# A change to a kernel

A Trainium2 kernel in raw Bass. Each change is traced through the code before it is run; then its result is given, and at the end why.

## The inputs

From the reference program:

~~~python
kernel_name = 'mk_decoder_preln_d1_seqx_r4_682b52'
~~~

The reference program's inputs, by name, type and shape:

~~~text
x: float32 [8, 512, 256]
ctx_1024: float32 [8, 64, 256]
mask_BxSxS2_if1: int32 [8, 512, 64]
L0_attn_w_qkv: float32 [768, 256]
L0_attn_w_out: float32 [256, 256]
L0_xattn_Wq: float32 [256, 256]
L0_xattn_bq: float32 [256]
L0_xattn_Wk: float32 [256, 256]
L0_xattn_bk: float32 [256]
L0_xattn_Wv: float32 [256, 256]
L0_xattn_bv: float32 [256]
L0_xattn_Wo: float32 [256, 256]
L0_xattn_bo: float32 [256]
L0_ffn_Wqkv: float32 [768, 256]
L0_ffn_bqkv: float32 [768]
L0_ffn_Wo: float32 [256, 256]
L0_ffn_bo: float32 [256]
L0_ffn_g1: float32 [256]
L0_ffn_be1: float32 [256]
L0_ffn_g2: float32 [256]
L0_ffn_be2: float32 [256]
L0_ffn_Wg: float32 [8, 256]
L0_ffn_W1: float32 [8, 256, 1024]
L0_ffn_b1: float32 [8, 1024]
L0_ffn_W2: float32 [8, 1024, 256]
L0_ffn_b2: float32 [8, 256]
~~~

## The kernel

This version passes the check below. Parts that the changes do not touch are left out, as marked.

~~~python
from contextlib import ExitStack
from itertools import islice
import concourse.bass as bass
from concourse import mybir
F32 = mybir.dt.float32
BF16 = mybir.dt.bfloat16
I32 = mybir.dt.int32
U32 = mybir.dt.uint32
ALU = mybir.AluOpType
ACT = mybir.ActivationFunctionType
AX = mybir.AxisListType
P = 128
B, S, D = 8, 512, 256
KD = D // P
TILES = S // P
HEADS, HD = 16, 16
WINDOW, PREFIX = 128, 16
CTX = 64
PAIRS = HEADS // 2
# ... lines 20 to 22 left out
STACKS = ((0, 0, 3), (3, 1, 2), (5, 2, 1))
EPS = 1e-5
QK_SCALE = HD ** -0.5
GROUP = 4
GROUPS = HEADS // GROUP
# ... lines 28 to 33 left out
        self.sem = ctx.enter_context(nc.semaphore(name))
        self.per, self.ahead = per, ahead
    def count(self, n, k):
        return n * self.per + (k + self.ahead)
# ... lines 38 to 41 left out
def wait_apart(eng, passed, sem, value):
    eng.wait_ge(sem, value)
    eng.sem_inc(passed.sem, 1)
# ... lines 45 to 55 left out
def layernorm_apply(nc, dve, x, out, moments, rstd, sig_rstd, sig_done, n):
    dve.wait_ge(sig_rstd.sem, sig_rstd.count(n, 1))
    for c in range(TILES):
        nc.vector.tensor_scalar(out[:, c, :], x[:, c, :], moments[:, c, 0:1], rstd[:, c:c + 1],
# ... lines 60 to 75 stand in the diff
HALF_FILLS = len(WINDOW_ORDER) // 2
WINDOW_ORDER[-2:-2] = [(2, 8), (3, 8)]
PROJECTIONS = ("q0", "k0", "q1", "k1")
def attention_program(nc, t, mem, later_loads):
    ctx = ExitStack()
    with ctx:
# ... lines 82 to 99 left out
        w_o2 = sb("w_o2", [P, KD, D])
# ... lines 101 to 129 left out
        shiftT = sb("shiftT", [P, S], BF16)
        shift2, shiftT2 = shift, shiftT
# ... lines 132 to 138 left out
        oT2 = sb("oT2", [P, KD, S])
        xT2 = oT2
        x1 = sb("x1", [P, TILES, D])
# ... lines 142 to 144 left out
        ctxT = sb("ctxT", [P, KD, 2, CTX])
        k2_parts = sb("k2_parts", [P, 3, KD, CTX], BF16)
        k2_rest = sb("k2_rest", [P, KD, CTX])
        k2_rows = sb("k2_rows", [SHIFT_ROWS, HEADS, CTX], BF16)
        v2 = sb("v2", [P, D])
# ... lines 150 to 187 left out
        max_free = signal("max_free", SCORE_MAX, 2 + EARLY_MAX - CROSS_MAX)
# ... lines 189 to 194 left out
        shift2_ready = cross_signal("shift2_ready", 1)
        shiftT2_ready = cross_signal("shiftT2_ready", 1)
        exp_full = signal("exp_full", CROSS_EXP + WINDOW_EXP, -CROSS_EXP)
        exp_done = signal("exp_done", CROSS_EXP + WINDOW_EXP, 2 - CROSS_EXP)
        probs_used = signal("probs_used", CROSS_SUMS + WINDOW_SUMS, 2 - CROSS_SUMS)
        sums_ready = signal("sums_ready", GROUPS)
# ... lines 201 to 204 left out
        oT2_ready = cross_signal("oT2_ready", KD)
        ctxT_ready = signal("ctxT_ready", 1)
        k2_hi = signal("k2_hi", KD)
        k2_left = signal("k2_left", KD)
        k2_mid = signal("k2_mid", 1)
        k2_lo = signal("k2_lo", 1)
        k2_stored = signal("k2_stored", 16 * 3 * KD)
        k2_loaded = signal("k2_loaded", 16 * len(STACKS))
        v2_biased = signal("v2_biased", 1)
        v2_ready = signal("v2_ready", 1)
        mask_ready = cross_signal("mask_ready", 1)
# ... lines 216 to 223 left out
        x1b_ready = cross_signal("x1b_ready", 1)
        x2_ready = cross_signal("x2_ready", 2)
# ... lines 226 to 228 left out
        sp_passed = signal("waits_passed_sync", 0)
# ... lines 230 to 241 left out
        def early_max(n, f):
            lacking = CROSS_MAX if isinstance(n, int) and n == -1 else 0
            return SCORE_MAX - EARLY_MAX + f + lacking
        def window_max(n, f):
# ... lines 246 to 254 stand in the diff
            return order, order.index(name)
        def work_claim(pe, n, name):
# ... lines 257 to 261 left out
            elif order is not FRONT_FILLS:
                pe.wait_ge(*released(n - 1, FILLS[j - 2]))
# ... lines 264 to 276 left out
        with nc.Block() as block:
            @block.sync
            def _(sp):
# ... lines 280 to 314 left out
                def split_front(n, tile):
                    heads = slice(8 * tile, 8 * tile + 8)
                    for part, sig in enumerate((part_hi, part_mid, part_lo)):
                        for side in range(2):
                            sp.wait_ge(sig.sem, sig.next(n, 2 * tile + side + 1))
# ... lines 320 to 326 stand in the diff
                def split_context_queries(n):
                    for tile in range(KD):
                        heads = slice(8 * tile, 8 * tile + 8)
                        for part, sig in enumerate((q2_hi, q2_mid, q2_lo)):
# ... lines 331 to 336 left out
                def stack_shift2(n):
                    sp.wait_ge(shiftT2_ready.sem, shiftT2_ready.count(n, 1))
                    for part in range(2):
                        sp.dma_start(q2_rows[SPLIT_ROWS + part:SPLIT_ROWS + part + 1, :, :],
                                     shiftT2[part * HEADS:(part + 1) * HEADS, :]).then_inc(shift2_stacked.sem, 16)
                def split_context_keys(n):
                    for part, (sig, count) in enumerate(((k2_hi, KD), (k2_mid, 1), (k2_lo, 1))):
# ... lines 344 to 349 stand in the diff
                    return src.rearrange("(c p) d -> p c d", p=P)
                def iteration(n, last):
                    first = isinstance(n, int) and n == 0
                    if not first:
# ... lines 354 to 356 left out
                    if not last:
                        sp.wait_ge(ln_done.sem, ln_done.count(n, TILES))
# ... lines 359 to 365 stand in the diff
                        sp.wait_ge(mask_ready.sem, mask_ready.count(n, 1))
                    sp.dma_start(mask_in[:, :, :], tiles_of(t["mask"][n])).then_inc(mask_loaded.sem, 16)
                    sp.wait_ge(shiftT_ready.sem, shiftT_ready.count(n, 1))
# ... lines 369 to 381 stand in the diff
                for tile in range(KD):
                    split_front(-1, tile)
# ... lines 384 to 393 left out
                sp.wait_ge(x2_stored.sem, x2_stored.count(B, 16))
            @block.gpsimd
            def _(pool):
# ... lines 397 to 412 left out
                def iteration(n, window=True, cross=True, last=False):
                    if cross:
                        layernorm_rstd(nc, pool, moments2, veps2, eps[:, :], half[:, :], rstd2, ln2_moments, ln2_veps, ln2_rstd, n)
                        pool.wait_ge(ln2_done.sem, ln2_done.count(n, TILES))
                        nc.gpsimd.tensor_tensor(x1[:, :, :], x1[:, :, :],
                                                b_o2[:, :].unsqueeze(1).broadcast_to([P, TILES, D]),
                                                ALU.add).then_inc(x1b_ready.sem, 1)
# ... lines 420 to 425 left out
                    if window:
                        pool.wait_ge(k2_mid.sem, k2_mid.count(n, 1))
# ... lines 428 to 443 left out
            def _(dve):
# ... lines 445 to 448 left out
                def split_rest(n, tiles):
                    for j in tiles:
                        ps = work_take(dve, n, PROJECTIONS[j])
                        dve.wait_ge(part_hi.sem, part_hi.next(n, j + 1))
                        nc.vector.scalar_tensor_tensor(rest[:, j, :], ps, QK_SCALE if j % 2 == 0 else 1.0, parts[:, 0, j, :],
                                                       ALU.mult, ALU.subtract).then_inc(part_rest.sem, 1)
# ... lines 455 to 459 left out
                def maximum(n, place, out_of, f):
                    dve.wait_ge(max_full.sem, max_full.count(n, place + 1))
                    out, src = out_of(f, ps_max[:, place % 2, :])
                    nc.vector.tensor_reduce(out, src, AX.X, ALU.max).then_inc(max_free.sem, 1)
# ... lines 464 to 466 left out
                def window_maxima(n, fills):
                    for f in fills:
                        if f >= EARLY_MAX:
                            maximum(n, window_max(n, f), window_fill, f)
                def context_maxima(n):
                    for f in range(CROSS_MAX):
                        maximum(n, cross_max(n, f), context_fill, f)
                    dve.wait_ge(max_free.sem, max_free.count(n, cross_max(n, CROSS_MAX)))
                    shift_parts(n, top2, shift2, shift2_hi, shift2_ready)
# ... lines 476 to 491 left out
                def normalise_heads(n, g):
                    ps = work_take(dve, n, f"s{g}").rearrange("p (c j w) -> p c j w", c=TILES, w=32)
                    k = g + 1 if g < GROUPS - 1 else 0
                    nc.vector.reciprocal(rsum[:, g % 2, :, :, :], ps[:, :, :, HD:HD + 1]).then_inc(sums_recip.sem, 1)
                    dve.wait_ge(sums_recip.sem, sums_recip.count(n, k))
                    cols = slice(GROUP * HD * g, GROUP * HD * (g + 1))
                    nc.vector.tensor_tensor(heads_out[:, :, cols].rearrange("p c (j w) -> p c j w", w=HD), ps[:, :, :, 0:HD],
# ... lines 499 to 505 stand in the diff
                                            ALU.mult).then_inc(oT2_ready.sem, 1)
                def residual(n, names, base, out, sig):
                    for i, name in enumerate(names):
                        ps = work_take(dve, n, name)
                        nc.vector.tensor_tensor(out[:, 2 * i:2 * i + 2, :], ps.rearrange("p (c d) -> p c d", c=2),
                                                base[:, 2 * i:2 * i + 2, :], ALU.add).then_inc(sig.sem, 1)
# ... lines 512 to 516 left out
                def context_key_rest(n):
                    ps = work_take(dve, n, "k2")
                    dve.wait_ge(k2_hi.sem, k2_hi.count(n, KD))
                    for tile in range(KD):
                        nc.vector.scalar_tensor_tensor(k2_rest[:, tile, :], ps[:, tile * CTX:(tile + 1) * CTX],
                                                       b_k2[:, tile:tile + 1], k2_parts[:, 0, tile, :],
                                                       ALU.add, ALU.subtract).then_inc(k2_left.sem, 1)
                def context_values(n):
                    ps = work_take(dve, n, "v2")
                    nc.vector.tensor_tensor(v2[:, :], ps[:, 0:D], b_v2[:, :], ALU.add).then_inc(v2_biased.sem, 1)
                    dve.wait_ge(v2_biased.sem, v2_biased.count(n, 1))
                    nc.vector.tensor_tensor(v2pair[:, :], v2[:, :], ctx_rows[:, :], ALU.mult).then_inc(v2_ready.sem, 1)
                def iteration(n, window=True, cross=True, last=False):
# ... lines 530 to 541 left out
                    if cross:
                        layernorm_apply(nc, dve, x1, xn2, moments2, rstd2, ln2_rstd, ln2_done, n)
                        dve.wait_ge(mask_loaded.sem, mask_loaded.count(n, 0))
                        nc.vector.tensor_scalar(mask_add[:, :, :, :],
                                                mask_in[:, :, :].unsqueeze(2).broadcast_to([P, TILES, 2, CTX]), 0, NEG_MASK,
                                                ALU.is_equal, ALU.mult).then_inc(mask_ready.sem, 1)
# ... lines 548 to 551 left out
                    if window:
                        window_maxima(n, range(BEFORE_Q0, BEFORE_Q1))
                    if cross:
                        context_query_rest(n, 1)
                    if window:
                        window_maxima(n, range(BEFORE_Q1, BEFORE_V1))
# ... lines 558 to 597 stand in the diff
                        if not last:
                            early_maxima(n, range(EARLY_BEFORE_S2, EARLY_MAX))
                dve.wait_ge(consts_set.sem, 7)
                dve.sem_inc(max_free.sem, 2)
# ... lines 602 to 611 left out
            def _(act):
                def copy_out(n, name, sig, pieces):
                    ps = work_take(act, n, name)
                    for out, src in pieces(ps):
                        nc.scalar.activation(out, src, ACT.Copy).then_inc(sig.sem, 1)
                def features(n, k):
                    copy_out(n, f"xT{k}", xT_ready, lambda ps: [(xT[:, k, :], ps)])
                def high_part(n, j):
                    ps = work_take(act, n, PROJECTIONS[j])
                    nc.scalar.activation(parts[:, 0, j, :], ps, ACT.Copy,
                                         scale=QK_SCALE if j % 2 == 0 else 1.0).then_inc(part_hi.sem, 1)
                def middle_part(n, j):
                    act.wait_ge(part_rest.sem, part_rest.next(n, j + 1))
                    nc.scalar.activation(parts[:, 1, j, :], rest[:, j, :], ACT.Copy).then_inc(part_mid.sem, 1)
                def shift_rows(n, name, out, sig):
                    ps = work_take(act, n, name)
                    nc.scalar.activation(out[:, :], ps.bitcast(BF16)[:, 0:S], ACT.Copy).then_inc(sig.sem, 1)
                def exps(n, user, fills):
                    for f, (lo, width) in fills:
                        act.wait_ge(exp_full.sem, exp_full.count(n, f + 1))
                        nc.scalar.activation(probs[:, user % 2, lo:lo + width], ps_exp[:, f % 2, 0:width],
                                             ACT.Exp).then_inc(exp_done.sem, 1)
                def probs_claim(n, user):
# ... lines 635 to 652 stand in the diff
                            copy_out(n, f"oT{k}", oT_ready, lambda ps: [(oT[:, k, :], ps)])
                    if window:
                        values(n, 0)
                    if cross:
                        for k in range(KD):
                            copy_out(n, f"xT2_{k}", xT2_ready, lambda ps: [(xT2[:, k, :], ps)])
                        for tile in range(KD):
                            ps = work_take(act, n, f"q2_{tile}")
                            nc.scalar.activation(q2_parts[:, 0, tile, :], ps, ACT.Identity,
                                                 bias=b_q2s[:, tile:tile + 1]).then_inc(q2_hi.sem, 1)
                            act.wait_ge(q2_left.sem, q2_left.count(n, tile + 1))
# ... lines 664 to 671 stand in the diff
                        ps = work_take(act, n, "k2")
# ... lines 673 to 707 stand in the diff
                    features(-1, k)
                for tile in range(KD):
                    for side in range(2):
                        high_part(-1, 2 * tile + side)
                    for side in range(2):
# ... lines 713 to 720 left out
            def _(pe):
                def features(n, k):
                    ps = work_claim(pe, n, f"xT{k}")
                    pe.wait_ge(ln_done.sem, ln_done.next(n, TILES))
                    for c in range(TILES):
                        mm = nc.tensor.transpose(ps[:, c * P:(c + 1) * P], xn[:, c, k * P:(k + 1) * P], identf[:, :])
                    mm.then_inc(work_full.sem, 1)
                def queries_or_keys(n, j):
# ... lines 729 to 751 left out
                def max_claim(n, f):
                    pe.wait_ge(max_free.sem, max_free.count(n, f - 1))
                    return ps_max[:, f % 2, :]
                def window_scores(n, f, early=False):
# ... lines 756 to 764 left out
                    q0 = c * P
# ... lines 766 to 781 left out
                def shift_transposes(n, name, src, ready):
                    ps = work_claim(pe, n, name)
                    pe.wait_ge(ready.sem, ready.count(n, 1))
                    for c in range(TILES):
                        mm = nc.tensor.transpose(ps.bitcast(BF16)[:, c * P:(c + 1) * P], src[:, c, :], ident[:, :])
                    mm.then_inc(work_full.sem, 1)
                def exp_claim(n, f):
# ... lines 789 to 795 stand in the diff
                            ps = exp_claim(n, f)
                            nc.tensor.matmul(ps[:, 0:mask.shape[-1]], ident[:, :], mask, start=True, stop=False, skip_group_check=True)
                            for i, kt in enumerate(tiles):
                                q0, q1 = kt * P, min(kt + 2, TILES) * P
                                mm = nc.tensor.matmul(ps[:, 256 * i:256 * i + q1 - q0], k_rows[:, h, kt * P:(kt + 1) * P],
                                                      q_rows[:, h, q0:q1], start=False, stop=True, skip_group_check=True)
                            mm.then_inc(exp_full.sem, 1)
# ... lines 803 to 807 left out
                    for j, h in enumerate(group_heads(g)):
                        mm = nc.tensor.matmul(ps[32 * j:32 * j + 32, 0:256], k_rows[:, h, 0:32], q_rows[:, h, 256:512],
                                              start=False, stop=True, skip_group_check=True)
# ... lines 811 to 821 stand in the diff
                    pr = probs[:, g % 2, :]
                    for j, h in enumerate(group_heads(g)):
                        if kt < TILES:
                            q0, q1 = kt * P, min(kt + 2, TILES) * P
                            lhsT = v_ones[:, kt, h, :]
                            rhs = pr[:, HEAD_COLS * j + 256 * kt:HEAD_COLS * j + 256 * kt + q1 - q0]
                        else:
                            q0, q1 = 256, 512
# ... lines 830 to 833 left out
                    if kt == TILES:
                        mm.then_inc(probs_used.sem, 1)
                def sums_transposes(n, g):
                    ps = work_claim(pe, n, f"s{g}")
                    pe.wait_ge(sums_ready.sem, sums_ready.count(n, g + 1 if g < GROUPS - 1 else 0))
                    for c in range(TILES):
                        mm = nc.tensor.transpose(ps[:, c * P:(c + 1) * P], sums[:, g % 2, c * P:(c + 1) * P], identf[:, :])
                    mm.then_inc(work_full.sem, 1)
# ... lines 842 to 848 left out
                def output(n, names, src, w, ready):
# ... lines 850 to 858 left out
                def source_features(n):
                    ps = work_claim(pe, n, "ctxT")
                    pe.wait_ge(ctx_loaded.sem, ctx_loaded.count(n, 32))
# ... lines 862 to 868 stand in the diff
                        for k in range(KD):
                            mm = nc.tensor.matmul(ps[:, tile * CTX:(tile + 1) * CTX], w_k2[:, k, tile * P:(tile + 1) * P],
# ... lines 871 to 876 stand in the diff
                                              start=(k == 0), stop=(k == KD - 1))
# ... lines 878 to 885 left out
                def context_queries(n, tile):
                    pe.wait_ge(xT2_ready.sem, xT2_ready.count(n, KD))
                    ps = work_claim(pe, n, f"q2_{tile}")
                    for k in range(KD):
# ... lines 890 to 900 stand in the diff
                        nc.tensor.matmul(ps.rearrange("p (h k) -> p h k", h=8), ident[:, :],
# ... lines 902 to 907 left out
                        mm.then_inc(max_full.sem, 1)
# ... lines 909 to 915 stand in the diff
                    for odd in range(2):
                        mm = nc.tensor.matmul(ps[CTX * odd:CTX * odd + CTX, :], k2_rows[:, 2 * i + odd, :], q2_rows[:, 2 * i + odd, :],
                                              start=False, stop=True, skip_group_check=True)
                    mm.then_inc(exp_full.sem, 1)
                def context_values(n, tile, side):
                    if side == 0:
# ... lines 922 to 931 stand in the diff
                                              v2pair[:, w] if side == 0 else ctx_rows[:, 0:32],
                                              probs[:, tile, 512 * j:512 * j + 512],
                                              start=True, stop=True, skip_group_check=True)
                    if side == 1:
                        mm.then_inc(probs_used.sem, 1)
                def iteration(n, window=True, cross=True, last=False):
                    def maxima(lo, hi):
                        if window:
                            for f in range(max(lo, EARLY_MAX), hi):
                                window_scores(n, f)
# ... lines 942 to 958 left out
                    maxima(BEFORE_Q0, BEFORE_Q1)
                    if cross:
                        context_queries(n, 1)
                    maxima(BEFORE_Q1, BEFORE_V1)
# ... lines 963 to 1021 stand in the diff
                                sums_transposes(n, 2)
                            for f in islice(early, 2 if j else 0):
                                window_scores(n, f, early=True)
                pe.wait_ge(first_loaded.sem, 16 * (1 + KD))
                pe.sem_inc(probs_used.sem, 2)
# ... lines 1027 to 1076 left out
        elif name in ("b_v", "b_o", "g1", "be1"):
# ... lines 1078 to 1083 left out
def mixing_program(nc, t, mem, consts, keep):
    ctx = ExitStack()
    with ctx:
# ... lines 1087 to 1116 left out
        shiftT = sb("m_shiftT", [P, S], BF16)
# ... lines 1118 to 1126 left out
        first = sb("m_first", [P, TILES])
# ... lines 1128 to 1170 left out
        max_free = signal("m_max_free", TILES, 2)
# ... lines 1172 to 1174 left out
        exp_full = signal("m_exp_full", TILES)
        exp_done = signal("m_exp_done", TILES, 2)
        probs_used = signal("m_probs_used", TILES, 2)
# ... lines 1178 to 1200 left out
        sp_passed = signal("m_waits_passed_sync", 0)
# ... lines 1202 to 1227 left out
        with nc.Block() as block:
# ... lines 1229 to 1321 left out
            def _(dve):
                def ln_statistics(m):
                    dve.wait_ge(x_loaded.sem, x_loaded.count(m, 16 * B))
# ... lines 1325 to 1335 left out
                def maxima(n):
                    for c in range(TILES):
                        dve.wait_ge(max_full.sem, max_full.count(n, c + 1))
                        nc.vector.tensor_reduce(top[:, c, :], ps_max[:, c % 2, :].rearrange("p (h k) -> p h k", h=MH),
                                                AX.X, ALU.max).then_inc(max_free.sem, 1)
# ... lines 1341 to 1506 left out
                def features(n):
                    for k in range(KD):
                        ps = work_claim(pe, n, f"xT{k}")
                        pe.wait_ge(ln_done.sem, ln_done.count(n, TILES))
                        for c in range(TILES):
                            mm = nc.tensor.transpose(ps[:, c * P:(c + 1) * P], xn[:, c, k * P:(k + 1) * P], identf[:, :])
                        mm.then_inc(work_full.sem, 1)
                def queries_or_keys(n, tiles):
                    pe.wait_ge(xT_ready.sem, xT_ready.count(n, KD))
                    for j in tiles:
                        ps = work_claim(pe, n, ("q0", "q1", "k0", "k1")[j])
                        for k in range(KD):
                            mm = nc.tensor.matmul(ps, w_qkv[:, k, j * P:(j + 1) * P], xT[:, k, :],
                                                  start=(k == 0), stop=(k == KD - 1))
                        mm.then_inc(work_full.sem, 1)
# ... lines 1522 to 1544 left out
                def shift_transposes(n):
                    ps = work_claim(pe, n, "shiftT")
                    pe.wait_ge(shift_ready.sem, shift_ready.count(n, 1))
                    for c in range(TILES):
                        mm = nc.tensor.transpose(ps.bitcast(BF16)[:, c * P:(c + 1) * P], shift[:, c, :], ident[:, :])
                    mm.then_inc(work_full.sem, 1)
# ... lines 1551 to 1813 left out
                def features(j, s):
                    act.wait_ge(yT_full.sem, yT_full.count(j, 1))
                    nc.scalar.activation(yT[:, s, :], ps_yT[:, s, 0:KD * P], ACT.Copy).then_inc(yT_ready.sem, 1)
# ... lines 1817 to 1826 left out
                def features(i, u):
                    await_row(pe, i, u)
                    for k in range(KD):
                        mm = nc.tensor.transpose(ps_yT[:, u % 2, k * P:(k + 1) * P], row[:, u % UNROLL, k * P:(k + 1) * P],
                                                 identf[:, :])
                    mm.then_inc(yT_full.sem, 1)
# ... lines 1833 to 1884 left out
    first = np.where(i[None, :] < PREFIX, 0, previous)
# ... lines 1886 to 1944 left out
~~~

## The check

Each version is built for the chip and then run in the instruction-level simulator with its race detector on. The run must end, and the outputs must be finite and agree with the reference within bounds. A version can fail by a data race, a semaphore race, a deadlock, NaN or inf, wrong values, a read of memory that it has not written, or a refusal by the build. The simulator fills memory that was never written with NaN and refuses most reads of bytes that still belong to an earlier tile.

## Change 1, to the kernel above

~~~diff
--- before.py
+++ after.py
@@ -60,16 +60,15 @@
                                 ALU.subtract, ALU.mult).then_inc(sig_done.sem, 1)
 CROSS_FILLS = ["s3", "oT0", "oT1", "out0", "out1", "xT2_0", "xT2_1", "q2_0", "q2_1", "shiftT2", "out2_0", "out2_1"]
 FRONT_FILLS = ["xT0", "xT1", "q0", "k0", "q1", "k1"]
-FILLS = ["s3", "oT0", "oT1", "out0", "out1", "v0", "xT2_0", "xT2_1", "q2_0", "q2_1", "v1", "vg", "shiftT2", "ctxT",
-         "k2", "v2", "shiftT", "xT0", "xT1", "q0", "k0", "out2_0", "out2_1", "q1", "s0", "k1", "s1", "s2"]
+FILLS = ["s3", "oT0", "oT1", "out0", "out1", "v0", "xT2_0", "xT2_1", "q2_0", "q2_1", "v1", "vg", "ctxT", "k2", "shiftT",
+         "shiftT2", "xT0", "xT1", "q0", "k0", "s0", "q1", "s1", "k1", "out2_0", "out2_1", "v2", "s2"]
 FIRST_FILLS = [f for f in FILLS if f not in CROSS_FILLS]
 LAST_FILLS = [f for f in FILLS if f not in FRONT_FILLS]
 CROSS_MAX, WINDOW_MAX = 2 * TILES, 30
 EARLY_MAX = 4
-EARLY_BEFORE_S2 = min(EARLY_MAX, GROUP + 1)
+EARLY_BEFORE_S2 = min(EARLY_MAX, 1)
 SCORE_MAX = CROSS_MAX + WINDOW_MAX
-BEFORE_HEADS, BEFORE_OUTPUT, BEFORE_V0, BEFORE_XT2, BEFORE_Q0, BEFORE_Q1, BEFORE_V1 = 2, 4, 6, 8, 10, 12, 16
-BEFORE_CROSS, BEFORE_SHIFT2 = 24, 26
+BEFORE_HEADS, BEFORE_OUTPUT, BEFORE_V0, BEFORE_XT2, BEFORE_Q0, BEFORE_Q1, BEFORE_V1 = 4, 6, 8, 10, 12, 14, 20
 CROSS_EXP, WINDOW_EXP = PAIRS, 9 * GROUPS
 CROSS_SUMS, WINDOW_SUMS = KD, GROUPS
 WINDOW_ORDER = [(c, j) for half in range(2) for c in range(TILES) for j in range(8) if j // (2 if c == 0 else 4) == half]
@@ -246,9 +245,19 @@
             late = f - EARLY_MAX
             if isinstance(n, int) and n == 0:
                 return CROSS_MAX + late
-            return late if f < BEFORE_CROSS else late + CROSS_MAX
+            return late
         def cross_max(n, f):
-            return (0 if isinstance(n, int) and n == B else BEFORE_CROSS) - EARLY_MAX + f
+            return (0 if isinstance(n, int) and n == B else WINDOW_MAX) - EARLY_MAX + f
+        def exp_window(n, g):
+            first = isinstance(n, int) and n == 0
+            return 9 * g + (CROSS_EXP if first or g >= GROUPS // 2 else 0)
+        def exp_cross(n, i):
+            return i + (0 if isinstance(n, int) and n == B else 9 * GROUPS // 2)
+        def user_window(n, g):
+            first = isinstance(n, int) and n == 0
+            return g + (CROSS_SUMS if first or g >= GROUPS // 2 else 0)
+        def user_cross(n, tile):
+            return tile + (0 if isinstance(n, int) and n == B else GROUPS // 2)
         def work_place(n, name):
             special = {-1: FRONT_FILLS, 0: FIRST_FILLS, B - 1: LAST_FILLS, B: CROSS_FILLS}
             order = special.get(n, FILLS) if isinstance(n, int) else FILLS
@@ -320,7 +329,7 @@
                             store_part(t["qk_parts"][side, part, :, heads, :], parts[:, part, 2 * tile + side, :],
                                        qk_stored[tile])
                     if not (isinstance(n, int) and n == -1):
-                        wait_apart(sp, sp_passed, exp_full.sem, exp_full.count(n, CROSS_EXP + WINDOW_EXP // KD * (tile + 1)))
+                        wait_apart(sp, sp_passed, exp_full.sem, exp_full.count(n, exp_window(n, GROUPS // KD * (tile + 1) - 1) + 9))
                     sp.wait_ge(qk_stored[tile].sem, qk_stored[tile].next(n, 16 * 6))
                     stack_rows(q_rows[:, heads, :], t["qk_parts"][0, :, :, heads, :], True, rows_loaded[tile])
                     stack_rows(k_rows[:, heads, :], t["qk_parts"][1, :, :, heads, :], False, rows_loaded[tile])
@@ -344,6 +353,7 @@
                         sp.wait_ge(sig.sem, sig.count(n, count))
                         for tile in range(KD):
                             store_part(t["ctx_k_parts"][part, :, 8 * tile:8 * tile + 8, :], k2_parts[:, part, tile, :], k2_stored)
+                    wait_apart(sp, sp_passed, exp_full.sem, exp_full.count(n, exp_window(n, GROUPS // 2)))
                     sp.wait_ge(k2_stored.sem, k2_stored.count(n, 16 * 3 * KD))
                     stack_rows(k2_rows[:, :, :], t["ctx_k_parts"], False, k2_loaded)
                 def tiles_of(src):
@@ -359,7 +369,6 @@
                         load_x(n + 1)
                     if not first:
                         split_context_queries(n)
-                        stack_shift2(n)
                         sp.wait_ge(x1_ready.sem, x1_ready.count(n, 2))
                     sp.dma_start(x_res[:, :, :], tiles_of(t["x"][n])).then_inc(xres_loaded.sem, 16)
                     if not first:
@@ -369,13 +378,15 @@
                     for part in range(2):
                         sp.dma_start(q_rows[SPLIT_ROWS + part:SPLIT_ROWS + part + 1, :, :],
                                      shiftT[part * HEADS:(part + 1) * HEADS, :]).then_inc(shift_stacked.sem, 16)
+                    if not first:
+                        stack_shift2(n)
                     if not last:
                         split_front(n, 0)
-                    split_context_keys(n)
                     if not first:
                         store_x2(n)
                     if not last:
                         split_front(n, 1)
+                    split_context_keys(n)
                 def store_x2(n):
                     sp.wait_ge(x2_ready.sem, x2_ready.count(n, 2))
                     sp.dma_start(tiles_of(t["x2"][n - 1]), x1[:, :, :]).then_inc(x2_stored.sem, 16)
@@ -499,7 +510,7 @@
                                             rsum[:, g % 2, :, :, :].broadcast_to([P, TILES, GROUP, HD]),
                                             ALU.mult).then_inc(heads_ready.sem, 1)
                 def normalise_cross(n, tile):
-                    dve.wait_ge(probs_used.sem, probs_used.count(n, tile + 1))
+                    dve.wait_ge(probs_used.sem, probs_used.count(n, user_cross(n, tile) + 1))
                     nc.vector.reciprocal(rden[:, :], ps_out[:, 1, :]).then_inc(out2_recip.sem, 1)
                     dve.wait_ge(out2_recip.sem, out2_recip.count(n, tile + 1))
                     nc.vector.tensor_tensor(oT2[:, tile, :], ps_out[:, 0, :], rden[:, :],
@@ -558,40 +569,35 @@
                         if isinstance(n, int) and n == 0:
                             dve.wait_ge(consts_loaded.sem, 16 * N_CONST)
                         prefix_values(n)
-                        window_maxima(n, range(BEFORE_V1, BEFORE_CROSS))
-                    if cross:
-                        context_maxima(n)
-                    if window:
-                        window_maxima(n, range(BEFORE_CROSS, WINDOW_MAX))
-                        dve.wait_ge(max_free.sem, max_free.count(n, SCORE_MAX - EARLY_MAX))
+                        window_maxima(n, range(BEFORE_V1, WINDOW_MAX))
+                        dve.wait_ge(max_free.sem, max_free.count(n, window_max(n, WINDOW_MAX)))
                         nc.vector.tensor_tensor(top[:, 2:4, :], top[:, 2:4, :], top_prefix[:, :, :],
                                                 ALU.max).then_inc(top_joined.sem, 1)
                         dve.wait_ge(top_joined.sem, top_joined.count(n, 1))
                         shift_parts(n, top, shift, shift_hi, shift_ready)
+                    if cross:
+                        context_maxima(n)
+                    if window:
                         context_key_rest(n)
                         if not last:
                             ln_first(n + 1)
+                            split_rest(n, (0, 1))
+                        normalise_heads(n, 0)
                     if cross:
                         normalise_cross(n, 0)
-                    if cross:
-                        dve.wait_ge(probs_used.sem, probs_used.count(n, KD))
-                    if window:
-                        context_values(n)
-                    if cross:
-                        normalise_cross(n, 1)
-                        dve.wait_ge(x1b_ready.sem, x1b_ready.count(n, 1))
-                    if window:
-                        if not last:
-                            split_rest(n, (0, 1))
-                    if cross:
-                        residual(n, ("out2_0", "out2_1"), x1, x1, x2_ready)
                     if window:
                         if not last:
                             split_rest(n, (2,))
-                        normalise_heads(n, 0)
-                        if not last:
-                            split_rest(n, (3,))
                         normalise_heads(n, 1)
+                    if cross:
+                        normalise_cross(n, 1)
+                    if window and not last:
+                        split_rest(n, (3,))
+                    if cross:
+                        dve.wait_ge(x1b_ready.sem, x1b_ready.count(n, 1))
+                        residual(n, ("out2_0", "out2_1"), x1, x1, x2_ready)
+                    if window:
+                        context_values(n)
                         if not last:
                             early_maxima(n, range(EARLY_BEFORE_S2))
                         normalise_heads(n, 2)
@@ -635,18 +641,19 @@
                     act.wait_ge(probs_used.sem, probs_used.count(n, user - 1))
                 def head_exps(n, g, j):
                     cols = [(HEAD_COLS * j, 512), (HEAD_COLS * j + 512, 384)] if j < GROUP else [(GROUP * HEAD_COLS, 256)]
-                    exps(n, CROSS_SUMS + g, list(enumerate(cols, CROSS_EXP + 9 * g + 2 * j)))
+                    exps(n, user_window(n, g), list(enumerate(cols, exp_window(n, g) + 2 * j)))
                 def group_sums(n, g):
-                    act.wait_ge(probs_used.sem, probs_used.count(n, CROSS_SUMS + g + 1))
+                    act.wait_ge(probs_used.sem, probs_used.count(n, user_window(n, g) + 1))
                     if not (isinstance(n, int) and n == 0 and g < 2):
                         act.wait_ge(heads_ready.sem, heads_ready.count(n, g - 1))
                     nc.scalar.activation(sums[:, g % 2, :], ps_out[:, g % 2, :], ACT.Copy).then_inc(sums_ready.sem, 1)
                 def values(n, i):
                     copy_out(n, f"v{i}", v_ready, lambda ps: [
                         (v_ones[:, 2 * i:2 * i + 2, :, 0:HD], ps.rearrange("p (c h w) -> p c h w", c=2, w=HD))])
-                def cross_exps(n, tile):
-                    probs_claim(n, tile)
-                    exps(n, tile, [(4 * tile + j, (512 * j, 512)) for j in range(4)])
+                def cross_exp(n, i):
+                    if i % 4 == 0:
+                        probs_claim(n, user_cross(n, i // 4))
+                    exps(n, user_cross(n, i // 4), [(exp_cross(n, i), (512 * (i % 4), 512))])
                 def iteration(n, window=True, cross=True, last=False):
                     if cross:
                         for k in range(KD):
@@ -664,8 +671,6 @@
                             nc.scalar.activation(q2_parts[:, 1, tile, :], q2_rest[:, tile, :], ACT.Copy).then_inc(q2_mid.sem, 1)
                     if window:
                         values(n, 1)
-                    if cross:
-                        shift_rows(n, "shiftT2", shiftT2, shiftT2_ready)
                     if window:
                         copy_out(n, "ctxT", ctxT_ready, lambda ps: [
                             (ctxT[:, :, :, :].rearrange("p k r c -> p (k r c)"), ps[:, 0:KD * P])])
@@ -673,35 +678,52 @@
                         for tile in range(KD):
                             nc.scalar.activation(k2_parts[:, 0, tile, :], ps[:, tile * CTX:(tile + 1) * CTX], ACT.Identity,
                                                  bias=b_k2[:, tile:tile + 1]).then_inc(k2_hi.sem, 1)
-                    if cross:
-                        cross_exps(n, 0)
-                    if window:
                         shift_rows(n, "shiftT", shiftT, shiftT_ready)
-                    if cross:
-                        cross_exps(n, 1)
-                    if window:
-                        for g in range(GROUPS):
-                            probs_claim(n, CROSS_SUMS + g)
+                    front = window and not last
+                    if window:
+                        probs_claim(n, user_window(n, 0))
+                    for j in range(GROUP + 1):
+                        if window:
+                            head_exps(n, 0, j)
+                        if j == 0 and cross:
+                            shift_rows(n, "shiftT2", shiftT2, shiftT2_ready)
+                        if j in (2, 3) and front:
+                            features(n, j - 2)
+                    if window:
+                        act.wait_ge(k2_left.sem, k2_left.count(n, KD))
+                        nc.scalar.activation(k2_parts[:, 1, :, :], k2_rest[:, :, :], ACT.Copy).then_inc(k2_mid.sem, 1)
+                        probs_claim(n, user_window(n, 1))
+                        for j in range(GROUP + 1):
+                            head_exps(n, 1, j)
+                            if j in (1, 3) and front:
+                                high_part(n, j // 2)
+                            if j in (2, 4) and front:
+                                middle_part(n, j // 2 - 1)
+                        group_sums(n, 0)
+                    if cross:
+                        for i in range(4):
+                            cross_exp(n, i)
+                    if window:
+                        group_sums(n, 1)
+                    for i in range(4, PAIRS):
+                        if cross:
+                            cross_exp(n, i)
+                        if i == 5 and front:
+                            high_part(n, 2)
+                    if front:
+                        middle_part(n, 2)
+                    if window:
+                        for g in (2, 3):
+                            probs_claim(n, user_window(n, g))
                             for j in range(GROUP + 1):
                                 head_exps(n, g, j)
-                                if last:
-                                    continue
-                                if g == 0 and j in (1, 2):
-                                    features(n, j - 1)
-                                if g == 1 and j in (1, 3):
-                                    middle_part(n, j // 2)
-                                if g == 1 and j in (0, 2):
-                                    high_part(n, j // 2)
-                                if g == 2 and j in (2, 4):
-                                    middle_part(n, 1 + j // 2)
-                                if g == 2 and j in (1, 3):
-                                    high_part(n, 2 + j // 2)
-                            if g == 0:
-                                act.wait_ge(k2_left.sem, k2_left.count(n, KD))
-                                nc.scalar.activation(k2_parts[:, 1, :, :], k2_rest[:, :, :], ACT.Copy).then_inc(k2_mid.sem, 1)
-                            else:
-                                group_sums(n, g - 1)
-                        group_sums(n, GROUPS - 1)
+                                if (g, j) == (2, 1) and front:
+                                    high_part(n, 3)
+                                if (g, j) == (3, 0) and front:
+                                    middle_part(n, 3)
+                            if g == 3:
+                                group_sums(n, 2)
+                        group_sums(n, 3)
                 act.wait_ge(consts_set.sem, 7)
                 act.sem_inc(exp_done.sem, 2)
                 for k in range(KD):
@@ -789,7 +811,7 @@
                     pe.wait_ge(exp_done.sem, exp_done.count(n, f - 1))
                     return ps_exp[:, f % 2, :]
                 def window_shifted(n, g, j):
-                    f = CROSS_EXP + 9 * g + 2 * j
+                    f = exp_window(n, g) + 2 * j
                     if j < GROUP:
                         h = group_heads(g)[j]
                         for tiles, mask in (((0, 1), mask_kq[:, 0:512]), ((2, 3), mask_kq[:, 256:640])):
@@ -811,11 +833,14 @@
                     mm.then_inc(exp_full.sem, 1)
                 def window_values(n, g, kt):
                     if kt == 0:
-                        if g >= 2:
-                            pe.wait_ge(sums_ready.sem, sums_ready.count(n, g - 1))
-                        elif not (isinstance(n, int) and n == 0):
+                        if isinstance(n, int) and n == 0:
+                            if g >= 2:
+                                pe.wait_ge(sums_ready.sem, sums_ready.count(n, g - 1))
+                        elif g >= 2:
                             pe.wait_ge(oT2_ready.sem, oT2_ready.count(n, KD))
-                        pe.wait_ge(exp_done.sem, exp_done.count(n, CROSS_EXP + 9 * g + 9))
+                        else:
+                            pe.wait_ge(sums_ready.sem, sums_ready.count(n, 0))
+                        pe.wait_ge(exp_done.sem, exp_done.count(n, exp_window(n, g) + 9))
                         if g == 0:
                             pe.wait_ge(v_ready.sem, v_ready.count(n, 2))
                             pe.wait_ge(vprefix_ready.sem, vprefix_ready.count(n, 1))
@@ -862,7 +887,7 @@
                     for k in range(KD):
                         mm = nc.tensor.transpose(ps[:, k * P:(k + 1) * P], ctx_in[:, k * P:(k + 1) * P], identf[:, :])
                     mm.then_inc(work_full.sem, 1)
-                def source_kv(n):
+                def source_keys(n):
                     ps = work_claim(pe, n, "k2")
                     pe.wait_ge(ctxT_ready.sem, ctxT_ready.count(n, 1))
                     for tile in range(KD):
@@ -871,6 +896,7 @@
                                                   ctxT[:, k, 0, :], start=(tile == 0 and k == 0), stop=(k == KD - 1),
                                                   skip_group_check=True)
                     mm.then_inc(work_full.sem, 1)
+                def source_values(n):
                     ps = work_claim(pe, n, "v2")
                     for k in range(KD):
                         mm = nc.tensor.matmul(ps[:, 0:D], ctxT[:, k, :, :].rearrange("p r c -> p (r c)"), w_v2[:, k, :],
@@ -890,11 +916,12 @@
                         mm = nc.tensor.matmul(ps, w_q2[:, k, tile * P:(tile + 1) * P], xT2[:, k, :],
                                               start=(k == 0), stop=(k == KD - 1))
                     mm.then_inc(work_full.sem, 1)
-                def context_scores(n):
-                    pe.wait_ge(mask_ready.sem, mask_ready.count(n, 1))
-                    pe.wait_ge(k2_loaded.sem, k2_loaded.count(n, 0))
-                    for f in range(CROSS_MAX):
-                        tile, c = f // TILES, f % TILES
+                def context_scores(n, tile):
+                    if tile == 0:
+                        pe.wait_ge(mask_ready.sem, mask_ready.count(n, 1))
+                        pe.wait_ge(k2_loaded.sem, k2_loaded.count(n, 0))
+                    for c in range(TILES):
+                        f = TILES * tile + c
                         if c == 0:
                             pe.wait_ge(q2_loaded[tile].sem, q2_loaded[tile].count(n, 16 * len(STACKS)))
                         ps = max_claim(n, cross_max(n, f))
@@ -909,7 +936,7 @@
                 def context_shifted(n, i):
                     if i == 0:
                         pe.wait_ge(shift2_stacked.sem, shift2_stacked.count(n, 32))
-                    ps = exp_claim(n, i)
+                    ps = exp_claim(n, exp_cross(n, i))
                     for c in range(TILES):
                         nc.tensor.matmul(ps[:, c * P:(c + 1) * P], mask_add[:, c, :, :].rearrange("p r k -> p (r k)"),
                                          ident[:, :], start=(c == 0), stop=False, skip_group_check=True)
@@ -922,10 +949,11 @@
                         if tile == 0:
                             pe.wait_ge(v2_ready.sem, v2_ready.count(n, 0))
                         if tile == 0:
-                            pe.wait_ge(sums_ready.sem, sums_ready.count(n, 0))
+                            left = 0 if isinstance(n, int) and n == B else GROUPS // 2
+                            pe.wait_ge(sums_ready.sem, sums_ready.count(n, left))
                         else:
                             pe.wait_ge(oT2_ready.sem, oT2_ready.count(n, 1))
-                        pe.wait_ge(exp_done.sem, exp_done.count(n, 4 * tile + 4))
+                        pe.wait_ge(exp_done.sem, exp_done.count(n, exp_cross(n, 4 * tile + 3) + 1))
                     for j in range(GROUP):
                         w = slice(32 * (4 * tile + j), 32 * (4 * tile + j) + 32)
                         mm = nc.tensor.matmul(ps_out[32 * j:32 * j + 32, side, :],
@@ -963,59 +991,69 @@
                     if window:
                         values(n, 1)
                         prefix_values(n)
-                    maxima(BEFORE_V1, BEFORE_CROSS)
-                    if cross:
-                        context_scores(n)
-                    maxima(BEFORE_CROSS, BEFORE_SHIFT2)
-                    if cross:
-                        shift_transposes(n, "shiftT2", shift2, shift2_ready)
+                    maxima(BEFORE_V1, WINDOW_MAX)
                     if window:
                         source_features(n)
-                    maxima(BEFORE_SHIFT2, WINDOW_MAX)
-                    if window:
-                        source_kv(n)
-                    if cross:
-                        for i in range(PAIRS // 2):
-                            context_shifted(n, i)
-                        for side in range(2):
-                            context_values(n, 0, side)
-                    if window:
+                    if cross:
+                        context_scores(n, 0)
+                    if window:
+                        source_keys(n)
                         shift_transposes(n, "shiftT", shift, shift_ready)
                     if cross:
-                        for i in range(PAIRS // 2, PAIRS):
-                            context_shifted(n, i)
-                    if cross:
-                        for side in range(2):
-                            context_values(n, 1, side)
+                        context_scores(n, 1)
+                    front = window and not last
                     if window:
                         pe.wait_ge(shift_stacked.sem, shift_stacked.count(n, 32))
-                        for j in range(GROUP + 1):
+                    for j in range(GROUP + 1):
+                        if window:
                             window_shifted(n, 0, j)
-                            if j in (1, 2) and not last:
-                                features(n, j - 1)
+                        if j == 0 and cross:
+                            shift_transposes(n, "shiftT2", shift2, shift2_ready)
+                        if j in (2, 3) and front:
+                            features(n, j - 2)
+                    if window:
                         for j in range(GROUP + 1):
                             window_shifted(n, 1, j)
                             window_values(n, 0, j)
-                            if j in (0, 2) and not last:
+                            if j in (1, 3) and front:
                                 queries_or_keys(n, j // 2)
-                    if cross:
-                        output(n, ("out2_0", "out2_1"), oT2, w_o2, oT2_ready)
-                    if window:
-                        for j in range(GROUP + 1):
-                            window_shifted(n, 2, j)
+                    for j in range(GROUP + 1):
+                        if j < PAIRS // 2 and cross:
+                            context_shifted(n, j)
+                        if window:
                             window_values(n, 1, j)
                             if j == 2:
                                 sums_transposes(n, 0)
-                            elif j in (1, 3) and not last:
-                                queries_or_keys(n, 2 + j // 2)
-                        early = iter(range(0 if last else EARLY_MAX))
+                    if cross:
+                        for side in range(2):
+                            context_values(n, 0, side)
+                    for i in range(PAIRS // 2, PAIRS):
+                        if cross:
+                            context_shifted(n, i)
+                        if i == 5 and front:
+                            queries_or_keys(n, 2)
+                        if i == 6 and window:
+                            sums_transposes(n, 1)
+                    if cross:
+                        for side in range(2):
+                            context_values(n, 1, side)
+                    if window:
                         for j in range(GROUP + 1):
+                            window_shifted(n, 2, j)
+                            if j == 1 and front:
+                                queries_or_keys(n, 3)
+                    early = iter(range(EARLY_MAX if front else 0))
+                    for j in range(GROUP + 1):
+                        if window:
                             window_shifted(n, 3, j)
                             window_values(n, 2, j)
-                            if j == 0:
-                                sums_transposes(n, 1)
-                            for f in islice(early, 1):
-                                window_scores(n, f, early=True)
+                        if j == 2 and cross:
+                            output(n, ("out2_0", "out2_1"), oT2, w_o2, oT2_ready)
+                        if j == 3 and window:
+                            source_values(n)
+                        for f in islice(early, j > 3):
+                            window_scores(n, f, early=True)
+                    if window:
                         for j in range(GROUP + 1):
                             window_values(n, 3, j)
                             if j == 1:
~~~

### Trace

1. Hunks, in order.
- FILLS is permuted, EARLY_BEFORE_S2 becomes 1, and the BEFORE_* points move.
- window_max and cross_max put every context fill after the window fills. exp_window, exp_cross, user_window and user_cross are new.
- SP: the front wait is restated, split_context_keys gains an exp_full wait and moves last, and stack_shift2 moves behind the shiftT stacking.
- DVE: normalise_cross index, and a new order with context_values last.
- ACT: shiftT2 moves inside group 0, and cross exps sit between groups 1 and 2.
- PE: window_shifted/window_values indices and waits, source_kv split, context_scores by tile, new exp_claim index and context_values waits, new interleaving.

2. Work banks. The steady PE claims are ..., v1, vg, ctxT, k2, shiftT, shiftT2, xT0, xT1 (group 0, j=2,3), q0, k0 (group 1, j=1,3), s0, q1 (i=5), s1 (i=6), k1 (group 2, j=1), out2_0, out2_1, v2, s2. That is FILLS name for name, 28 entries. The filtered lists have 16, 22 and 12, all even, so bank parity holds. Consumers on DVE take k2, q0, k0, s0, q1, s1, k1, out2, v2, s2; ACT takes its own in order. The first claim of n+1 uses `FILLS[j - 2]`: v2 and s2, which are also last in LAST_FILLS. Part of work_claim, the n = 0 case included, is left out.

3. Maxima places. For n≥1, window late fills take 0..25, cross takes 26..33, early takes 34..37. For n=0, window takes 8..33, then early 34. DVE waits `max_free.count(n, window_max(n, WINDOW_MAX))`: 26, or 34 at n=0, exactly the fills made. At n=B cross starts at -4, which matches the missing early four.

4. Exp places. For n≥1: groups 0 and 1 take 0..17, cross 18..25, groups 2 and 3 take 26..43. PE claims and ACT exps follow that order. At n=0, exp_window is 8..43; exp_full has ahead -8, so group 0 starts at count 1. At n=B the base is 8·44-8=344, equal to 36+7·44.

5. Probs users. w0,w1,c0,c1,w2,w3 are 0..5; parities 0,1,0,1,0,1 match PE's `probs[:, g % 2, :]` and `probs[:, tile, ...]`. A claim waits for user-1 completions, so the buffer's earlier user is finished.

6. ps_out banks. w0 and w1 wait `sums_ready.count(n, 0)`, all four sums of n-1. c0 writes both banks after `sums_ready.count(n, left)` with left=2, so groups 0 and 1 are copied. c1 waits oT2_ready 1. w2 and w3 wait oT2_ready KD, after DVE has read both banks. At n=0 the g-1 waits give 1 and 2. At n=B left=0 covers group 3 of n-1. Each overwrite has a wait.

7. `shift2, shiftT2 = shift, shiftT` is the delicate alias. Does DVE overwrite shift with the cross shift while PE still transposes it? shift_transposes("shiftT") stands between context_scores tile 0 and tile 1; context_maxima waits max_full for tile 1. The Trainium skill's TensorE page states that MATMULs start and complete in program order, so the transposes are over. For shiftT: ACT writes the cross rows after `head_exps(n, 0, 0)`, whose exp_full follows PE's wait for shift_stacked 32. The next window rows come after cross exps, behind shift2_stacked. Both directions close.

8. k2_rows. The new SP wait is count(n, exp_window(n, 2)) = 26 at n≥1, past fill 25, the last context_shifted. At n=0 it resolves to 18, the fills of two groups, reachable. On the last iteration, with no split_front, this wait does the work. Can ACT overwrite k2_parts in n+1 before the late stores end? PE waits k2_loaded.count(n, 0) in context_scores(n, 0), ahead of source_keys; loading follows the k2_stored wait. Closed.

9. ctxT, v2 and v2pair. source_values now reads ctxT late, but the next ctxT copy takes a PE fill issued afterwards. The removed DVE wait on probs_used KD guarded v2pair; residual now precedes it and takes out2 fills, issued by PE after context_values tile 1. At n=0 there is no cross reader. The v2_biased wait remains.

10. rden: normalise_cross(1) overwrites it after probs_used for c1, which PE issued after oT2_ready 1. oT2 is xT2: output reads precede the next xT2 transposes on PE.

11. Deadlock through early group fills. PE shiftT2 needs k2 released; DVE does context_key_rest after context_maxima without needing shiftT2. xT0 needs shiftT copied, xT1 needs shiftT2 copied: ACT does both before features. LN and Pool order are partly left out, but ACT still takes features before k2_mid as before.

12. Deadlock, middle. PE s0 needs group_sums(0), after ACT middle_part(1), after DVE split_rest(1), after k0 at j=3 of group 1: already issued. PE q1 needs k0 released. ACT high_part(2) follows cross exp 5, as PE issues q1 after fill 5. Context_values(0) waits group_sums(1), which needs w1, issued before it. k1 needs q1 released: DVE split_rest(2) follows normalise_cross(0), which c0 has fed.

13. Deadlock, tail. w2 needs normalise_cross(1), which needs s1 and c1, both issued. ACT middle_part(3) at (3, 0) needs split_rest(3), with k1 and part_hi ready. v2 claims after out2_0, freed by residual; residual needs x1b_ready only beyond that. s2 needs out2_1. At n=0, v2 needs s1 and s2 needs k1, both earlier on DVE. LAST_FILLS gives s0 after shiftT and s1 after shiftT2, both copied.

14. SP. stack_shift2 waits ACT, fed by shift_stacked that SP already issued. split_front(0) waits exp_full 18 and stacks rows before store_x2, so early scores need nothing later. `islice(early, j > 3)` takes a bool, an integer in Python; one early fill goes before s2, matching EARLY_BEFORE_S2=1.

15. Weighing: no cycle, mismatched index or open overwrite is found. The riskiest access is DVE's cross write into the shared shift buffer, closed by the max_full wait for context tile 1 behind the transposes. The hidden Pool and work_claim lines leave some doubt. The forecast is a pass.

Verdict before the run: it passes the check (chance of passing: 83 in 100).

### Result

The version passed the check.

## Why change 1 passed

A near version failed with a data race:

~~~text
RaceCondition: Single-core race (core 0)
WRITE(k2_rows) without proper synchronization with prior op READ(k2_rows) which is PE instruction #745, but this WRITE is only synchronized with PE instructions through #736. The current op is SDMA packets on HWDGE queue of SP (qSPDynamicHW) engines 0,1,2,3,4,5,6,7,8,9,10,11,12,13,14,15 (#143 on engine 0).
Prior Instruction I-3006 :  PE Matmult out=[dt.float32@ps_b_set:[[1024, 64], [1, 512]]] in=[dt.bfloat16@q2_rows_set:[[8192, 98], [1, 512]], dt.bfloat16@k2_rows_set:[[1024, 98], [1, 64]]] start_tensor_calc=False stop_tensor_calc=True tile_size=(128, 64) tile_position=(0, 0) 
[cut]
~~~

From that version to this one:

~~~diff
--- before.py
+++ after.py
@@ -354,4 +354,5 @@
                         for tile in range(KD):
                             store_part(t["ctx_k_parts"][part, :, 8 * tile:8 * tile + 8, :], k2_parts[:, part, tile, :], k2_stored)
+                    wait_apart(sp, sp_passed, exp_full.sem, exp_full.count(n, exp_window(n, GROUPS // 2)))
                     sp.wait_ge(k2_stored.sem, k2_stored.count(n, 16 * 3 * KD))
                     stack_rows(k2_rows[:, :, :], t["ctx_k_parts"], False, k2_loaded)
@@ -382,9 +383,9 @@
                     if not last:
                         split_front(n, 0)
-                    split_context_keys(n)
                     if not first:
                         store_x2(n)
                     if not last:
                         split_front(n, 1)
+                    split_context_keys(n)
                 def store_x2(n):
                     sp.wait_ge(x2_ready.sem, x2_ready.count(n, 2))
~~~

The easiest place to break is the overwrite of `k2_rows`. The change moves the `context_shifted` matmuls behind the window scores of groups 0 and 1, so for n≥1 they use exp fills 18 to 25. In the near version `split_context_keys(n)` directly followed `split_front(n, 0)`, whose `exp_full` wait ends at `exp_window(n, 1) + 9` = 18 fills. The key-side waits do not cover the cross matmuls.

The message fits. A PE matmult reading `k2_rows` into a 64-partition output (the `odd` = 0 matmul of `context_shifted`) is #745, while the SP DMA write is synchronised only through #736.

This version waits for `exp_full.count(n, exp_window(n, GROUPS // 2))`, which is 26 fills for n≥1, the last of them the final `context_shifted`. TensorE matmuls complete in program order (Trainium skill, TensorE page), so one counter covers every earlier read.

The move also orders the write: `split_front(n, 1)` waits for 44 fills, and `store_x2(n)` waits for a residual fed by `out2` fills that PE issues after the cross matmuls. Either edit alone looks enough from the printed lines; not run. The deciding rule comes from the code and the message: a DMA that overwrites rows which matmuls read must be ordered behind the last of those matmuls.

On a chip. No chip run of this version is shown, and a pass in the simulator leaves that open.

The trace in hindsight. The forecast was right. Step 8 decided it, with 26 fills past cross fill 25.

One clause there is false: "On the last iteration, with no split_front, this wait does the work". `store_x2(n)` runs first and waits `x2_ready.count(n, 2)`; that residual takes `out2` fills issued after every `context_shifted`, so the write is already ordered there. Step 1's "context_values last" is also inexact: on DVE, `early_maxima` and `normalise_heads(n, 2)` still follow it.

The other numbers hold on recount: 28, 16, 22 and 12 work fills, maxima 26 to 33 and 34 to 37, and 344 = 36 + 7·44.

Steps 2 and 11 leaned partly on left-out lines (`work_claim`, LN and Pool order). The pass settles those doubts for the simulator only. Step 7's shift alias was also closed by real lines.

To carry over. When a change moves the matmuls that read a DMA-filled buffer later in the schedule, recount the DMA's counter wait against the new index of the last reader, and check which other waits on the issuing queue already cover it.
